# A change to a kernel

A Trainium2 kernel in raw Bass. Each change is traced through the code before it is run; then its result is given, and at the end why.

## The inputs

From the reference program:

~~~python
kernel_name = 'mk_xattn_ffn_d2_seqx_r8_913b9a'
~~~

The reference program's inputs, by name, type and shape:

~~~text
x: float32 [2, 256, 128]
ctx_1024: float32 [2, 512, 128]
mask_SxS2_ik0: int32 [256, 512]
L0_xattn_w_q: float32 [128, 128]
L0_xattn_b_q: float32 [128]
L0_xattn_w_k: float32 [128, 128]
L0_xattn_b_k: float32 [128]
L0_xattn_w_v: float32 [128, 128]
L0_xattn_b_v: float32 [128]
L0_xattn_w_out: float32 [128, 128]
L0_xattn_b_out: float32 [128]
L0_ffn_gate_w: float32 [16, 128]
L0_ffn_gate_bias: float32 [16]
L0_ffn_w1: float32 [16, 96, 128]
L0_ffn_w2: float32 [16, 128, 96]
L0_ffn_w3: float32 [16, 96, 128]
L0_ffn_ws1: float32 [96, 128]
L0_ffn_ws2: float32 [128, 96]
L0_ffn_ws3: float32 [96, 128]
L1_xattn_Wq: float32 [128, 128]
L1_xattn_bq: float32 [128]
L1_xattn_Wk: float32 [128, 128]
L1_xattn_bk: float32 [128]
L1_xattn_Wv: float32 [128, 128]
L1_xattn_bv: float32 [128]
L1_xattn_Wo: float32 [128, 128]
L1_xattn_bo: float32 [128]
L1_xattn_ln_g: float32 [128]
L1_xattn_ln_b: float32 [128]
L1_ffn_gate_w: float32 [128, 8]
L1_ffn_w1: float32 [8, 128, 256]
L1_ffn_b1: float32 [8, 256]
L1_ffn_ln1_g: float32 [8, 256]
L1_ffn_ln1_b: float32 [8, 256]
L1_ffn_w2: float32 [8, 256, 128]
L1_ffn_b2: float32 [8, 128]
L1_ffn_ln_g: float32 [128]
L1_ffn_ln_b: float32 [128]
~~~

## The kernel

This version passes the check below. Parts that the changes do not touch are left out, as marked.

~~~python
from contextlib import ExitStack
import numpy as np
import concourse.bass as bass
from concourse import mybir
F32, BF16, I32 = mybir.dt.float32, mybir.dt.bfloat16, mybir.dt.int32
ALU = mybir.AluOpType
ACT = mybir.ActivationFunctionType
AX = mybir.AxisListType
B, S, S2, D = 2, 256, 512, 128
H, DK = 16, 8
QT, KT = S // 128, S2 // 128
PARTS = 3
STACK = PARTS * PARTS * DK
PAD_ROW, MAX_ROW = 64, 96
Q_ROWS = (slice(0, 64), slice(64, STACK))
MG = 2
ROWS_K = MAX_ROW + MG * PARTS
E0, I0 = 16, 96
T0 = E0 * I0 // 128
E1, H1 = 8, 256
GROUPS0 = 4
HG = 4
NG = H // HG
VW = 32
WIDE = 96
SCALE = float(DK) ** -0.5
EPS = 1e-5
MASKED = -float(2.0 ** 100)
LOWEST = -3.0e38
NOWHERE, TAKEN = 3.3e38, 3.2e38
# ... lines 31 to 36 stand in the diff
PV_LAG = LAG + HG
HEADS = B * H
OUT_COPY_STEP = (PV_LAG + 2, PV_LAG + 3)
OUT_TURN_STEP = (PV_LAG + 5, PV_LAG + 5)
LAST_WINDOW = B * E1 // 2 - 1
# ... lines 42 to 44 left out
COL_B1 = COL_G1 + 2 * E1
NCOLS = COL_B1 + 2 * E1
def attention_ffn_kernel(nc, x, ctxT, mask, maskT, attn_w, cols, rows, gate_bias, ties, ident,
                         gate0, gate1, wg0, wu0, wd0, wsd0, select0, wu1, bu1, wd1, bd1, out):
    ctx = ExitStack()
    with ctx:
# ... lines 51 to 54 left out
        k_bounce = [nc.dram_tensor(f"k_bounce{i}", [PARTS, 128, S2 + APART], BF16, kind="Internal").ap()
# ... lines 56 to 58 left out
        x_sb = sb("x_sb", [128, B, QT, D])
        ctxT_sb = sb("ctxT_sb", [128, B, S2])
        probs = sb("probs", [128, 2 * HG, KT * S])
        mask_q = probs[:, 0, :].bitcast(I32).rearrange("p (t k) -> p t k", t=QT)
        mask_k = probs[:, 1, :].bitcast(I32).rearrange("p (t q) -> p t q", t=KT)
        experts_w = sb("experts_w", [128, 2 * (T0 * 128 + I0) + T0 * D])
        early = sb("early", [128, 4 * (2 * S2 + PARTS * S2 // 2)])
        shared_area = sb("shared_area", [128, T0 * 128])
        aw = sb("aw", [128, 2, 4, 128])
        W_K, W_Q, W_V, W_O = 0, 1, 2, 3
# ... lines 69 to 94 left out
        q_rest = sb("q_rest", [128, S])
        q_part = [sb(f"q_part{b}", [128, PARTS, S], BF16) for b in range(B)]
        k_stack = sb("k_stack", [ROWS_K, B, H, S2], BF16)
# ... lines 98 to 104 left out
        signs = sb("signs", [ROWS_K, MG, 2], BF16)
# ... lines 106 to 121 left out
        norm = {n: [sb(f"norm_{n}{b}", [128, QT, D]) for b in range(B)] for n in ("a0", "f0", "f1")}
# ... lines 123 to 128 left out
        xT["a1n"], xT["f1"] = xT["a0"], xT["f0"]
        REST = D - 1
        xT_one = [sb(f"xT_one{b}", [D, S]) for b in range(B)]
# ... lines 132 to 142 left out
        combine = [[sb(f"combine0{b}", [128, QT, E0]) for b in range(B)], [c[:, :, 0:E1] for c in combine_wide]]
# ... lines 144 to 151 left out
        wu1_last = late(0, E1 * H1, "p (e n) -> p e n", e=E1)
        hn1 = late(12 * S, 2 * QT * 2 * H1, "p (u t e n) -> p u t e n", u=2, t=QT, e=2)
        hid1 = late(12 * S + 2 * QT * 2 * H1, 8 * S, "p (u k s) -> p u k s", u=2, k=4)
        PAIRS0 = T0 // 2 + 1
        st1 = sb("st1", [128, 4, 6])
        mv1 = sb("mv1", [128, 2, 4, 2])
        ve1 = sb("ve1", [128, 4])
# ... lines 159 to 164 stand in the diff
        MISC, OUT = 7, 6
        ld = {n: sem(f"ld_{n}") for n in ("ctx0", "ctx1", "x", "aw0", "aw1", "col", "row", "ident", "mask_q", "mask_k",
                                          "router", "wg0", "wu0", "wd0", "sel", "wu1", "wu1_last", "bu1", "wd1")}
        consts_ready = sem("consts_ready")
# ... lines 169 to 173 left out
        signs_ready = sem("signs_ready")
        k_zeroed = [sem(f"k_zeroed{b}") for b in range(B)]
        q_zeroed = [sem(f"q_zeroed{b}") for b in range(B)]
        k_signed = [sem(f"k_signed{b}") for b in range(B)]
# ... lines 178 to 192 left out
        q_parts = [sem(f"q_parts{i}") for i in range(4)]
# ... lines 194 to 198 left out
        misc_ready = sem("misc_ready")
        misc_free = sem("misc_free")
        for_max = sem("for_max")
        max_done = sem("max_done")
        max_parts = sem("max_parts")
# ... lines 204 to 210 left out
        var_ready = {n: sem(f"var_{n}") for n in norm}
        rstd_ready = {n: sem(f"rstd_{n}") for n in norm}
        normed = {n: sem(f"normed_{n}") for n in norm if n != "out"}
# ... lines 214 to 228 left out
        rstd1_ready = sem("rstd1_ready")
# ... lines 230 to 233 left out
        norm1_done = [sem(f"norm1_done{t}") for t in range(QT)]
# ... lines 235 to 242 left out
        acc_done = sem("acc_done")
# ... lines 244 to 248 left out
        use = {}
# ... lines 250 to 264 left out
        def _(pe):
            mm = pe.matmul
            def misc(name):
                if use:
                    pe.wait_ge(misc_free, len(use))
                use[name] = len(use) + 1
            def k_projection(i):
# ... lines 272 to 274 left out
                mm(bank[:, i, :], aw[:, l, W_K, :], ctxT_sb[:, b, :], start=True, stop=True).then_inc(k_proj, 1)
            def v_projection(i, at):
# ... lines 277 to 281 left out
                for t in range(KT):
                    last = mm(bank[:, at, t * D:(t + 1) * D], ctxT_sb[:, b, t * 128:(t + 1) * 128],
                              aw[:, l, W_V, :], start=True, stop=True)
                last.then_inc(v_proj, 1)
            def transpose_tokens(n, b):
# ... lines 287 to 290 left out
                for t in range(QT):
                    last = pe.transpose(bank[:, MISC, t * 128:(t + 1) * 128], norm[n][b][:, t, :], idf[:, :])
                last.then_inc(misc_ready, 1)
            def q_projection(l, b):
# ... lines 295 to 297 left out
                mm(bank[:, MISC, 0:S], aw[:, l, W_Q, :], xT[n][b][:, :], start=True, stop=True).then_inc(misc_ready, 1)
            def score_rows(n, qt):
                l, b, h = n // HEADS, n % HEADS // H, n % H
                if n == MG and qt == 0:
                    pe.wait_ge(first_stacked, 16 * (PARTS + len(Q_ROWS)))
                if n == HG and qt == 0:
                    pe.wait_ge(second_stacked, 16 * (PARTS + len(Q_ROWS)))
                if n == 2 * HG and qt == 0:
                    pe.wait_ge(k_stacked[0], 16 * PARTS)
                    pe.wait_ge(q_stacked[0], 16 * len(Q_ROWS))
                if l == 1 and h == 0 and qt == 0:
                    pe.wait_ge(k_stacked[B + b], 16 * PARTS)
                    pe.wait_ge(heads_stacked[b], 16 * len(Q_ROWS))
                if l == 1 and h == HG and qt == 0:
                    pe.wait_ge(q_stacked[B + b], 16 * len(Q_ROWS))
                if n == H and qt == 0:
                    pe.wait_ge(k_stacked[1], 16 * PARTS)
                    pe.wait_ge(q_stacked[1], 16 * len(Q_ROWS))
                if n == HEADS and qt == 0:
                    pe.wait_ge(hid0_ready, unit(1, SHARED - 3) + 1)
                if n >= 1:
                    pe.wait_ge(max_done, 2 * (n - 1) + qt + 1)
                mm(bank[:, qt, :], q_stack[0:STACK, b, h, qt * 128:(qt + 1) * 128],
                   k_stack[0:STACK, b, h, :], start=True, stop=True).then_inc(for_max, 1)
            def own_rows(n, qt):
                if n == 0 and qt == 0:
                    pe.wait_ge(own_ready, 1 + MG)
# ... lines 325 to 327 left out
                mm(bank[:, qt, :], q_own[n][:, qt * 128:(qt + 1) * 128], k_whole[:, :], start=True, stop=True)\
                    .then_inc(for_max, 1)
            def keep_busy(at, count):
                for _ in range(count):
                    mm(bank[:, at, :], idb[:, :], k_part[0][:, 0, :], start=True, stop=True)
            def keep_out_busy(count):
                pe.wait_ge(res_ready[2], QT * B)
                keep_busy(OUT, count)
            def max_transpose(g):
                pe.wait_ge(max_parts, g + 1)
# ... lines 338 to 340 left out
                o = bank[:, MISC, 0:S // 2].bitcast(BF16)
                for t in range(QT):
                    last = pe.transpose(o[:, t * 128:(t + 1) * 128], max_part[:, g % 2, t, :], idb[:, :])
                last.then_inc(misc_ready, 1)
            def score_cols(n, kts):
                l, b, h = n // HEADS, n % HEADS // H, n % H
                if kts[0] == 0:
                    if n % MG == 0:
                        pe.wait_ge(max_copied, n // MG + 1)
                    if n == 0:
                        pe.wait_ge(k_signed[0], 2)
                        pe.wait_ge(k_evacuated, 4)
                        pe.wait_ge(mask_ready, 2)
                        pe.wait_ge(v_copied[2], 1)
                    if n == 1:
# ... lines 356 to 362 stand in the diff
                        pe.wait_ge(exp_done, n - 1)
                at = 2 + 2 * (n % 2)
                if l == 0:
                    mm(bank[:, at + kts[0] // 2, :], idb[:, :],
                       bias_k[:, kts[0]:kts[0] + 2, :].rearrange("p t q -> p (t q)"), start=True, stop=False)
                for kt in kts:
                    o = bank[:, at + kt // 2, kt % 2 * S:(kt % 2 + 1) * S]
                    last = mm(o, k_stack[:, b, h, kt * 128:(kt + 1) * 128], q_stack[:, b, h, :],
                              start=(l == 1), stop=(l == 1 or kt == kts[-1]))
                if kts[-1] == KT - 1:
                    last.then_inc(scores_ready, 1)
            def values(g, kt):
# ... lines 375 to 385 left out
                for j in range(HG):
                    h = g % NG * HG + j
                    last = mm(bank[VW * j:VW * (j + 1), OUT, 0:S], v_ext[l][:, b * KT + kt, h * (DK + 1):h * (DK + 1) + VW],
                              probs[:, (g * HG + j) % (2 * HG), kt * S:(kt + 1) * S],
                              start=(kt == 0), stop=(kt == KT - 1))
                if kt == KT - 1:
                    last.then_inc(pv_done, 1)
            def o_transpose(g):
                pe.wait_ge(o_copied, g + 1)
                misc(f"o{g}")
                for t in range(QT):
                    last = pe.transpose(bank[:, MISC, t * 128:(t + 1) * 128], o_sb[:, g % 2, t * 128:(t + 1) * 128], idf[:, :])
                last.then_inc(misc_ready, 1)
            def att_transpose(l, b):
                pe.wait_ge(att_done, NG * (l * B + b + 1))
                misc(f"attT{l}{b}")
                for t in range(QT):
                    last = pe.transpose(bank[:, MISC, t * 128:(t + 1) * 128], att[l][b][:, t, :], idf[:, :])
                last.then_inc(misc_ready, 1)
            def out_projection(l, b):
                pe.wait_ge(attT_done, l * B + b + 1)
                misc(f"out{l}{b}")
                for t in range(QT):
                    last = mm(bank[:, MISC, t * D:(t + 1) * D], attT[l][b][:, t * 128:(t + 1) * 128], aw[:, l, W_O, :],
                              start=True, stop=True)
                last.then_inc(misc_ready, 1)
            def gate_logits(l, b):
# ... lines 413 to 416 left out
                for t in range(QT):
                    last = mm(bank[:, MISC, t * e:(t + 1) * e], xT[n][b][:, t * 128:(t + 1) * 128], w[:, :],
                              start=True, stop=True)
                last.then_inc(misc_ready, 1)
            def combine_transpose(l, b):
# ... lines 422 to 425 left out
                for t in range(QT):
                    if l == 0:
                        o = bank[0:WIDE, 1 if first else MISC, 0:128].bitcast(BF16)
                        last = pe.transpose(o[:, t * 128:(t + 1) * 128], c_part_wide[:, t, :], idb[:, :])
                    else:
                        last = pe.transpose(bank[0:WIDE, MISC, t * 128:(t + 1) * 128], combine_wide[b][:, t, :], idf[:, :])
                last.then_inc(c_turned if first else misc_ready, 1)
            def bias_down1(b):
                pe.wait_ge(c_ready[1], b + 1)
                misc(f"b2{b}")
                for t in range(QT):
                    last = mm(bank[:, MISC, t * D:(t + 1) * D], cT1[b][:, t * 128:(t + 1) * 128], bd1_sb[:, :],
                              start=True, stop=True)
                last.then_inc(misc_ready, 1)
            def spread0(b, i):
# ... lines 441 to 451 left out
                for j in range(2):
                    last = mm(bank[:, at, j * S:(j + 1) * S], sel[:, 2 * i + j, :], c_rows[b][:, :], start=True, stop=True)
                    if at == MISC and j == 0:
                        last.then_inc(misc_ready, 1)
                last.then_inc(c_spread, 1)
            def up0(b, i, tiles=(0, 1)):
# ... lines 458 to 472 left out
                for j in (0,) if shared else tiles:
                    t = 2 * i + j
                    mm(bank[0:m, at + j, 0:S], wg0_sb[:, t * 128:t * 128 + m], xT["f0"][b][:, :], start=True, stop=True)
                    last = mm(bank[0:m, at + j, S:2 * S], wu0_sb[:, t * 128:t * 128 + m], xT["f0"][b][:, :], start=True, stop=True)
                if shared or tiles[-1] == 1:
                    last.then_inc(gu_ready, 1)
            def down0(b, i):
# ... lines 480 to 490 left out
                for j in range(tiles):
                    w = wsd0_sb[:, :] if shared else wd0_sb[:, 2 * i + j, :]
                    for t in range(QT):
                        last = mm(bank[:, OUT, t * D:(t + 1) * D], hid0[0:m, u % 2, j, t * 128:(t + 1) * 128], w,
                                  start=(first and j == 0 and t == 0), stop=(end and j == tiles - 1), skip_group_check=True)
                last.then_inc(down0_done, 1)
            def up1(b, i):
# ... lines 498 to 500 left out
                if w == 0:
                    pe.wait_ge(max_done, 4 * HEADS)
                    pe.wait_ge(wu1_ready, E1)
# ... lines 504 to 507 left out
                for t in range(QT):
                    if w >= 2:
                        pe.wait_ge(norm1_done[t], 2 * (w - 1))
                    o = bank[:, 2 * (w % 2) + t, :]
                    last = mm(o, xT_one[b][:, t * 128:(t + 1) * 128],
                              wu1_sb[:, 2 * i:2 * i + 2, :].rearrange("p e n -> p (e n)"), start=True, stop=True)
                last.then_inc(up1_ready, 1)
            def transpose1(b, i):
                w = b * (E1 // 2) + i
                if w == 0:
                    pe.wait_ge(exp_done, 2 * HEADS)
                for e in range(2):
                    for t in range(QT):
                        pe.wait_ge(norm1_done[t], 2 * w + e + 1)
                    if w >= 1:
                        pe.wait_ge(gelu_done, 4 * (w - 1) + 2 * (e + 1))
                    for half in range(2):
                        for t in range(QT):
                            at = half * S + t * 128
                            last = pe.transpose(bank[:, 4 + e, at:at + 128],
                                                hn1[:, w % 2, t, e, half * 128:(half + 1) * 128], idf[:, :])
                        last.then_inc(tr1_ready, 1)
            def down1(b, i):
                w = b * (E1 // 2) + i
# ... lines 532 to 547 stand in the diff
                        last.then_inc(last_first, 1)
                last.then_inc(down1_done, 1)
            def attention(l, extra):
                for s in range(HEADS + PV_LAG):
                    n, columns = l * HEADS + s, s in head_of_step[l]
                    m = l * HEADS + head_of_step[l].get(s, 0)
# ... lines 554 to 560 stand in the diff
                        max_transpose(l * HEADS // MG + (s - 3) // MG)
                        score_rows(n, 1)
                    if columns and not opened:
                        score_cols(m, range(0, KT // 2))
                        score_cols(m, range(KT // 2, KT))
                    if rows and (opened or not (transposes and at_once)):
                        score_rows(n, 1)
                    if transposes and not at_once:
                        max_transpose(l * HEADS // MG + (s - 3) // MG)
# ... lines 570 to 586 left out
            transpose_tokens("a0", 1)
            own_rows(0, 0)
            own_rows(0, 1)
            q_projection(0, 1)
# ... lines 591 to 602 stand in the diff
                (31, lambda: transpose_tokens("f0", 0)),
                (33, lambda: gate_logits(0, 0)),
                (36, lambda: up0(0, SHARED)),
            ])
# ... lines 607 to 663 left out
            attention(1, [
# ... lines 665 to 670 left out
                (31, lambda: transpose_tokens("f1", 0)),
# ... lines 672 to 675 left out
                (40, lambda: bias_down1(0)),
# ... lines 677 to 685 left out
            transpose_tokens("f1", 1)
# ... lines 687 to 690 left out
            transpose1(0, 3)
            up1(1, 1)
            down1(0, 3)
            transpose1(1, 0)
# ... lines 695 to 705 stand in the diff
        @block.vector
        def _(dve):
            steps = [0]
            def then(ins):
                steps[0] += 1
                ins.then_inc(dve_step, 1)
                dve.wait_ge(dve_step, steps[0])
# ... lines 713 to 715 left out
            tt, ts, copy = dve.tensor_tensor, dve.tensor_scalar, dve.tensor_copy
# ... lines 717 to 721 left out
            def normalise(n, b, src):
                dve.wait_ge(rstd_ready[n], b + 1)
                for t in range(QT):
                    ins = ts(norm[n][b][:, t, :], src[:, t, :], mean_var[n, b][:, t, 0:1], rstd[n, b][:, t:t + 1],
                             ALU.subtract, ALU.mult)
# ... lines 727 to 730 left out
            def xT_copy(n, b):
                dve.wait_ge(misc_ready, use[f"xT_{n}{b}"])
                then(copy(xT[n][b][:, :], bank[:, MISC, 0:S]))
                dve.sem_inc(xT_ready[n], 1)
                dve.sem_inc(misc_free, 1)
            def q_split(l, b):
                i = l * B + b
                c = COL_BQ0
                dve.wait_ge(misc_ready, use[f"q{l}{b}"])
                then(ts(q_part[b][:, 0, :], bank[:, MISC, 0:S], col[:, c:c + 1], None, ALU.add))
# ... lines 741 to 748 stand in the diff
                                         in1=q_part[b][:, 0, :], op0=ALU.add, op1=ALU.subtract).then_inc(q_rest_ready, 1)
                dve.wait_ge(q_rest_ready, b + 1)
                dve.sem_inc(misc_free, 1)
            def q_third(b):
                dve.wait_ge(q_second, b + 1)
                tt(q_part[b][:, 2, :], q_rest[:, :], q_part[b][:, 1, :], ALU.subtract).then_inc(q_parts[B + b], 1)
            def head_max(n, qt):
                dve.wait_ge(for_max, 2 * n + qt + 1)
                g = n // MG
                if g >= 2 and n % MG == 0 and qt == 0:
                    dve.wait_ge(max_parts, g - 1)
                o = row_max[:, g % 2, qt, n % MG:n % MG + 1]
# ... lines 761 to 764 left out
                if n < HEADS:
                    ins = dve.tensor_tensor_reduce(discard[:, qt, :], bank[:, qt, :], bias_q[:, qt, :], 1.0, LOWEST,
                                                   ALU.add, ALU.max, o)
# ... lines 768 to 770 left out
            def divide(g):
                l, b = g // (B * NG), g % (B * NG) // NG
                dve.wait_ge(misc_ready, use[f"o{g}"])
                src = bank[:, MISC, 0:S].rearrange("p (t j v) -> p t j v", t=QT, j=HG)
                then(dve.reciprocal(rden[:, :, :], src[:, :, :, DK]))
                o = att[l][b][:, :, g % NG * HG * DK:(g % NG + 1) * HG * DK].rearrange("p t (j d) -> p t j d", j=HG)
                then(tt(o, src[:, :, :, 0:DK], rden[:, :, :].unsqueeze(3).to_broadcast([128, QT, HG, DK]), ALU.mult))
                dve.sem_inc(att_done, 1)
                dve.sem_inc(misc_free, 1)
            def attT_copy(l, b):
                dve.wait_ge(misc_ready, use[f"attT{l}{b}"])
                then(copy(attT[l][b][:, :], bank[:, MISC, 0:S]))
                dve.sem_inc(attT_done, 1)
                dve.sem_inc(misc_free, 1)
            def add_attention(l, b):
                s = 2 * l
                dve.wait_ge(misc_ready, use[f"out{l}{b}"])
# ... lines 788 to 790 left out
                dve.sem_inc(misc_free, 1)
                if s + 1 == 3:
                    dve.sem_inc(res_ready[3], 1)
# ... lines 794 to 801 left out
            def route0(b, part):
# ... lines 803 to 834 left out
                else:
# ... lines 836 to 846 left out
                    tt(c_part[:, :, 2, :], c_rest[:, :, :], c_part[:, :, 1, :], ALU.subtract).then_inc(combined[0], 1)
            def c_copy(l, b):
# ... lines 849 to 851 left out
                else:
                    dve.wait_ge(misc_ready, use[f"c{l}{b}"])
# ... lines 854 to 857 left out
                dve.sem_inc(c_ready[l], 1)
                if not first:
                    dve.sem_inc(misc_free, 1)
            def gate_shift1(b):
                dve.wait_ge(misc_ready, use[f"gate1{b}"])
# ... lines 863 to 865 left out
                dve.sem_inc(misc_free, 1)
                dve.sem_inc(gate_in, 1)
# ... lines 868 to 894 left out
            def weighed0(b, i):
# ... lines 896 to 900 left out
                if c == MISC:
                    dve.wait_ge(hid0_ready, u + 1)
                    dve.sem_inc(misc_free, 1)
# ... lines 904 to 906 left out
            def add_experts0(b):
                dve.wait_ge(down0_done, (b + 1) * PAIRS0)
                for t in range(QT):
                    ins = tt(res[2][b][:, t, :], bank[:, OUT, t * D:(t + 1) * D], res[1][b][:, t, :], ALU.add)
# ... lines 911 to 914 left out
            def stats1(b, i):
                w = b * (E1 // 2) + i
                dve.wait_ge(up1_ready, w + 1)
                if w >= 2:
                    dve.wait_ge(rstd1_ready, w - 1)
                    for t in range(QT):
                        dve.wait_ge(norm1_done[t], 2 * (w - 1))
                for t in range(QT):
                    for e in range(2):
                        k = 2 * t + e
                        ins = dve.bn_stats(st1[:, k, :], bank[:, 2 * (w % 2) + t, e * H1:(e + 1) * H1])
                        (then if k == 3 else noted)(ins)
                for k in range(4):
                    dve.bn_aggr(mv1[:, w % 2, k, :], st1[:, k, :]).then_inc(var1_ready, 1)
            def normalise1(b, i):
                w = b * (E1 // 2) + i
                dve.wait_ge(rstd1_ready, w + 1)
                if w - 1 in BOTH_ON_ACT:
                    dve.wait_ge(norm1_done[0], 2 * w)
                if w >= 2:
                    dve.wait_ge(tr1_ready, 4 * (w - 1))
                for e in range(2):
                    ts(hn1[:, w % 2, 0, e, :], bank[:, 2 * (w % 2), e * H1:(e + 1) * H1],
                       mv1[:, w % 2, e, 0:1], rs1[:, w % 2, e:e + 1], ALU.subtract, ALU.mult).then_inc(norm1_done[0], 1)
            def start_acc(b):
# ... lines 940 to 945 stand in the diff
                    dve.wait_ge(last_first, 1)
# ... lines 947 to 953 stand in the diff
                        dve.wait_ge(acc_done, 4 * w + QT)
                    elif i >= 1:
                        dve.wait_ge(acc_done, 4 * w)
# ... lines 957 to 963 stand in the diff
                norm_stats("out", b, acc[b])
            def finish(b):
                g = row[:, ROW_NAMES.index("lnf_g"), :]
                o = norm["out"][b]
                dve.wait_ge(var_ready["out"], QT * (b + 1))
                for t in range(QT):
                    ins = dve.scalar_tensor_tensor(out=o[:, t, :], in0=acc[b][:, t, :], scalar=mean_var["out", b][:, t, 0:1],
                                                   in1=g, op0=ALU.subtract, op1=ALU.mult)
# ... lines 972 to 974 left out
                for t in range(QT):
                    dve.scalar_tensor_tensor(out=result[:, b, t, :], in0=o[:, t, :], scalar=rstd["out", b][:, t:t + 1],
                                             in1=res_bias[3][b][:, t, :], op0=ALU.mult, op1=ALU.add).then_inc(stored_ready, 1)
            def attention(l, extra):
                for s in range(HEADS + PV_LAG):
# ... lines 980 to 982 left out
                    if BEGUN <= s < HEADS:
# ... lines 984 to 987 left out
                    if BEGUN <= s < HEADS:
# ... lines 989 to 992 left out
            def first_k_rest():
                dve.wait_ge(ld["col"], 16)
                dve.wait_ge(k_evacuated, 1)
                dve.scalar_tensor_tensor(out=k_rest[0][:, :], in0=bank[:, 0, :], scalar=col[:, COL_BK0:COL_BK0 + 1],
                                         in1=k_part[0][:, 0, :], op0=ALU.add, op1=ALU.subtract).then_inc(k_rest_ready[0], 1)
            def first_k_third():
                dve.wait_ge(k_second, 1)
                tt(k_part[0][:, 2, :], k_rest[0][:, :], k_part[0][:, 1, :], ALU.subtract).then_inc(k_parts[0], 1)
            def first_q_split():
                bias = col[:, COL_BQ0:COL_BQ0 + 1]
                dve.wait_ge(misc_ready, use["q00"])
                then(ts(q_part[0][:, 0, :], bank[:, MISC, 0:S], bias, None, ALU.add))
                dve.sem_inc(q_early, 1)
                then(dve.scalar_tensor_tensor(out=q_rest[:, :], in0=bank[:, MISC, 0:S], scalar=bias,
                                              in1=q_part[0][:, 0, :], op0=ALU.add, op1=ALU.subtract))
                dve.sem_inc(misc_free, 1)
                dve.sem_inc(rest_kept, 1)
                first_k_third()
                then(copy(q_part[0][:, 1, :], q_rest[:, :]))
                dve.sem_inc(q_early, 1)
                tt(q_part[0][:, 2, :], q_rest[:, :], q_part[0][:, 1, :], ALU.subtract).then_inc(q_parts[0], 1)
            dve.memset(k_stack[PAD_ROW:MAX_ROW, 0].bitcast(F32), 0.0).then_inc(k_zeroed[0], 1)
# ... lines 1015 to 1019 left out
            own = idf[MAX_ROW:ROWS_K, MAX_ROW:ROWS_K].rearrange("p (j a) -> p j a", j=MG)
            dve.tensor_reduce(pick[MAX_ROW:ROWS_K, :], own, AX.X, ALU.add).then_inc(picked, 1)
            normalise("a0", 0, x_sb[:, 0])
            dve.wait_ge(picked, 1)
            ts(signs[MAX_ROW:ROWS_K, :, :], pick[MAX_ROW:ROWS_K, :].unsqueeze(2).to_broadcast([ROWS_K - MAX_ROW, MG, 2]),
               -1.0, None, ALU.mult).then_inc(signs_ready, 1)
            first_k_rest()
            heads = idf[:, :].rearrange("p (d h) -> p h d", h=H)
            dve.tensor_reduce(head_of[:, :], heads[:, 0:MG, :], AX.X, ALU.add).then_inc(head_known, 1)
# ... lines 1029 to 1039 left out
            head_max(1, 0)
            head_max(1, 1)
            dve.wait_ge(q_added, 1)
            q_split(0, 1)
# ... lines 1044 to 1049 stand in the diff
                (31.5, lambda: xT_copy("f0", 0)),
                (34, lambda: route0(0, 0)),
                (34, lambda: route0(0, 1)),
                (36, lambda: route0(0, 2)),
# ... lines 1054 to 1093 left out
            attention(1, [
# ... lines 1095 to 1101 left out
                (30.5, lambda: normalise("f1", 0, res[3][0])),
                (31.5, lambda: xT_copy("f1", 0)),
# ... lines 1104 to 1106 left out
                (35, lambda: stats1(0, 0)),
                (36, lambda: c_copy(1, 0)),
                (37, lambda: normalise1(0, 0)),
                (38, lambda: stats1(0, 1)),
# ... lines 1111 to 1114 left out
            stats1(0, 2)
# ... lines 1116 to 1118 left out
            normalise("f1", 1, res[3][1])
            stats1(0, 3)
# ... lines 1121 to 1123 left out
            stats1(1, 0)
            accumulate1(0, 2)
            route1(1, 0)
            route1(1, 1)
# ... lines 1128 to 1141 stand in the diff
            accumulate1(1, 3)
            last_stats(1)
            finish(1)
        @block.scalar
        def _(act):
# ... lines 1147 to 1162 left out
            act.copy(k_stack[PAD_ROW:MAX_ROW, 1].bitcast(F32),
                     zero[PAD_ROW:MAX_ROW, :].unsqueeze(2).to_broadcast([MAX_ROW - PAD_ROW, H, S2 // 2])).then_inc(k_zeroed[1], 1)
            act.wait_ge(ld["col"], 16)
            def v_copy(i, at):
# ... lines 1167 to 1169 left out
                act.copy(v_heads[l][:, b * KT:(b + 1) * KT, :, 0:DK],
                         bank[:, at, :].rearrange("p (t h d) -> p t h d", t=KT, h=H)).then_inc(v_copied[i], 1)
            def first_xT_copy():
                act.wait_ge(misc_ready, use["xT_a00"])
                act.copy(xT["a0"][0][:, :], bank[:, MISC, 0:S]).then_inc(xT_ready["a0"], 1)
                act.wait_ge(xT_ready["a0"], 1)
                act.sem_inc(misc_free, 1)
            k_evacuate(0)
            first_xT_copy()
            act.dma_start(row[:, :, :], rows.to_broadcast([128, len(ROW_NAMES), D])).then_inc(ld["row"], 16)
            def k_sign(b, half):
                n = H // 2
                act.wait_ge(signs_ready, 1)
                pair = signs[MAX_ROW:ROWS_K, :, :].rearrange("p j c -> p (j c)").bitcast(F32)
                act.copy(k_stack[MAX_ROW:ROWS_K, b, half * n:(half + 1) * n].rearrange("p (g j) s -> p g (j s)", j=MG).bitcast(F32)
                         .rearrange("p g (j s) -> p g j s", j=MG),
                         pair.unsqueeze(1).unsqueeze(3).to_broadcast([ROWS_K - MAX_ROW, n // MG, MG, S2 // 2]))\
                    .then_inc(k_signed[b], 1)
# ... lines 1188 to 1200 left out
            def max_copy(g):
                b, h = g % (HEADS // MG) // (H // MG), g % (H // MG) * MG
                act.wait_ge(misc_ready, use[f"max{g}"])
                act.copy(q_stack[MAX_ROW:ROWS_K, b, h:h + MG, :],
                         bank[MAX_ROW:ROWS_K, MISC, 0:S // 2].bitcast(BF16).unsqueeze(1)
                         .to_broadcast([ROWS_K - MAX_ROW, MG, S])).then_inc(max_copied, 1)
                act.wait_ge(max_copied, g + 1)
                act.sem_inc(misc_free, 1)
# ... lines 1209 to 1218 left out
            def o_copy(g):
                act.wait_ge(pv_done, g + 1)
                if g >= 2:
                    act.wait_ge(misc_ready, use[f"o{g - 2}"])
                act.copy(o_sb[:, g % 2, :], bank[:, OUT, 0:S]).then_inc(o_copied, 1)
            def gate_exponential(l, b):
                e, src = (E0, bank[:, MISC, 0:QT * E0].rearrange("p (t e) -> p t e", t=QT)) if l == 0 else \
                    (E1, r_score[:, :, 0:E1])
                if l == 0:
                    act.wait_ge(misc_ready, use[f"gate0{b}"])
# ... lines 1229 to 1236 left out
                if l == 0:
                    act.wait_ge(gate_exp[l], b + 1)
                    act.sem_inc(misc_free, 1)
# ... lines 1240 to 1263 left out
            def normalise1(b, i):
                w = b * (E1 // 2) + i
                act.wait_ge(rstd1_ready, w + 1)
                if w >= 2:
                    act.wait_ge(tr1_ready, 4 * (w - 1))
                if w in BOTH_ON_ACT:
                    act.wait_ge(norm1_done[0], 2 * w)
                for e in range(2):
                    for t in (0, 1) if w in BOTH_ON_ACT else (1,):
                        k = 2 * t + e
                        act.activation(hn1[:, w % 2, t, e, :], bank[:, 2 * (w % 2) + t, e * H1:(e + 1) * H1], ACT.Identity,
                                       bias=shift1[:, w % 2, k:k + 1], scale=rs1[:, w % 2, k:k + 1]).then_inc(norm1_done[t], 1)
            def query_tokens(b):
                act.wait_ge(misc_ready, use[f"xT_a1n{b}"])
# ... lines 1278 to 1280 left out
                act.sem_inc(misc_free, 1)
            def q_first_part(b):
                act.wait_ge(q_written[b], 16 * PARTS)
                act.wait_ge(misc_ready, use[f"q1{b}"])
                act.activation(q_part[b][:, 0, :], bank[:, MISC, 0:S], ACT.Identity, bias=col[:, COL_BQ1:COL_BQ1 + 1])\
                    .then_inc(q_first, 1)
            def q_second_part(b):
                act.wait_ge(q_rest_ready, b + 1)
                act.copy(q_part[b][:, 1, :], q_rest[:, :]).then_inc(q_second, 1)
            def last_tokens():
                act.wait_ge(misc_ready, use["xT_f11"])
                act.copy(xT["f1"][1][:, :], bank[:, MISC, 0:S]).then_inc(xT_ready["f1"], 1)
                act.wait_ge(xT_ready["f1"], B)
                act.sem_inc(misc_free, 1)
            def with_one(b):
                act.wait_ge(xT_ready["f1"], b + 1)
                act.wait_ge(ones_ready, B)
                act.copy(xT_one[b][0:REST, :], xT["f1"][b][0:REST, :]).then_inc(xT_one_ready, 1)
            def gelu1(b, i):
                w = b * (E1 // 2) + i
                if w >= 2:
                    act.wait_ge(down1_done, w - 1)
                for e in range(2):
                    for half in range(2):
                        k = 2 * e + half
                        c = 2 * (2 * i + e) + half
                        act.wait_ge(tr1_ready, 4 * w + 2 * e + 2)
                        act.activation(hid1[:, w % 2, k, :], bank[:, 4 + e, half * S:(half + 1) * S], ACT.Gelu,
# ... lines 1309 to 1316 stand in the diff
            ])
            for i in range(4):
                act.wait_ge(k_written[i], 16)
            silu(0, SHARED)
# ... lines 1321 to 1369 left out
        def _(pool):
            steps = [0]
            def then(ins):
                steps[0] += 1
                ins.then_inc(pool_step, 1)
                pool.wait_ge(pool_step, steps[0])
# ... lines 1376 to 1382 left out
            def add_row(s, b, name):
# ... lines 1384 to 1391 left out
                pool.tensor_tensor(res_bias[s][b][:, :, :], res[s][b], r, ALU.add).then_inc(res_bias_ready[s], 1)
# ... lines 1393 to 1395 left out
            def q_zero(b):
                pool.memset(q_stack[PAD_ROW:MAX_ROW, b].bitcast(F32), 0.0).then_inc(q_zeroed[b], 1)
# ... lines 1398 to 1408 left out
            for l in range(2):
                pool.memset(v_ext[l][:, :, H * (DK + 1):], 0.0).then_inc(v_zeroed[l], 1)
# ... lines 1411 to 1419 left out
            def max_split(g):
                pool.wait_ge(max_done, 2 * MG * (g + 1))
                if g >= 2:
                    pool.wait_ge(misc_ready, use[f"max{g - 2}"])
                m = row_max[:, g % 2, :, :]
                own = max_part[:, g % 2, :, MAX_ROW:ROWS_K].rearrange("p t (j a) -> p t j a", j=MG)
                part = [own[:, :, :, a] for a in range(PARTS)]
                then(pool.tensor_copy(part[0], m))
                then(pool.tensor_tensor(max_rest[:, :, :], m, part[0], ALU.subtract))
                then(pool.tensor_copy(part[1], max_rest[:, :, :]))
                pool.tensor_tensor(part[2], max_rest[:, :, :], part[1], ALU.subtract).then_inc(max_parts, 1)
            def k_split(i, part):
                if part == 0:
                    pool.wait_ge(k_evacuated, i + 1)
                    pool.tensor_tensor(k_rest[i][:, :], k_full[i][:, :], k_part[i][:, 0, :], ALU.subtract)\
# ... lines 1435 to 1438 left out
                else:
                    pool.tensor_tensor(k_part[i][:, 2, :], k_rest[i][:, :], k_part[i][:, 1, :], ALU.subtract)\
                        .then_inc(k_parts[i], 1)
            def less_last_row(e):
                pool.wait_ge(ld["wu1"], 16)
                pool.wait_ge(ld["wu1_last"], 16)
                pool.tensor_tensor(wu1_sb[0:REST, e, :], wu1_sb[0:REST, e, :], wu1_last[0:REST, e, :], ALU.subtract)\
                    .then_inc(wu1_ready, 1)
            def zero_pads():
                pool.memset(sel[:, :, :], 0.0).then_inc(pads_zeroed, 1)
                pool.memset(c_part_wide[:, :, :], 0.0).then_inc(pads_zeroed, 1)
# ... lines 1450 to 1455 stand in the diff
                    for at, f in extra:
                        if at == g:
                            f()
            def own_heads():
                pool.wait_ge(k_rest_ready[0], 1)
                pool.tensor_tensor(k_whole[:, :], k_part[0][:, 0, :], k_rest[0][:, :], ALU.add).then_inc(own_ready, 1)
                pool.wait_ge(head_known, 1)
                pool.wait_ge(rest_kept, 1)
                pool.tensor_tensor(attT[0][0][:, :], q_part[0][:, 0, :], q_rest[:, :], ALU.add).then_inc(q_added, 1)
                pool.wait_ge(q_added, 1)
                for n in range(MG):
                    pool.tensor_scalar(q_own[n][:, :], attT[0][0][:, :], head_of[:, n:n + 1], None, ALU.mult).then_inc(own_ready, 1)
            def last_k_sign():
                n = H // 2
                pool.wait_ge(k_parts[1], 1)
                pool.wait_ge(own_ready, 1 + MG)
                pair = signs[MAX_ROW:ROWS_K, :, :].rearrange("p j c -> p (j c)").bitcast(F32)
                pool.tensor_copy(k_stack[MAX_ROW:ROWS_K, 0, n:H].rearrange("p (g j) s -> p g (j s)", j=MG).bitcast(F32)
                                 .rearrange("p g (j s) -> p g j s", j=MG),
                                 pair.unsqueeze(1).unsqueeze(3).to_broadcast([ROWS_K - MAX_ROW, n // MG, MG, S2 // 2]))\
                    .then_inc(k_signed[0], 1)
                pool.wait_ge(k_signed[0], 2)
            def second_query_pads():
                pool.wait_ge(max_parts, 1)
                q_zero(1)
            own_heads()
            pool.wait_ge(q_parts[0], 1)
            k_split(1, 0)
            k_split(1, 1)
            k_split(1, 2)
            last_k_sign()
            maxima(range(0, HEADS // MG), [
                (0, lambda: second_query_pads()),
                (2, lambda: v_bias(0)),
                (4, lambda: v_bias(1)),
                (5, lambda: zero_pads()),
                (6, lambda: add_row(0, 0, "bo0")),
                (7, lambda: v_bias(2)),
                (8, lambda: v_bias(3)),
                (8, lambda: k_split(2, 0)),
# ... lines 1496 to 1506 left out
            maxima(range(HEADS // MG, 2 * HEADS // MG), [
                (18, lambda: root("a1n", 1)),
                (19, lambda: add_row(2, 1, "bo1")),
                *[(21 + e, lambda e=e: less_last_row(e)) for e in range(E1)],
                (30, lambda: root("f1", 0)),
# ... lines 1512 to 1517 stand in the diff
                if w >= 2:
                    for t in range(QT):
                        pool.wait_ge(norm1_done[t], 2 * (w - 1))
                then(pool.tensor_tensor(rs1[:, w % 2, :], ve1[:, :], minus_half[:, :], ALU.pow))
                pool.tensor_tensor(shift1[:, w % 2, :], minus_mean[:, :], rs1[:, w % 2, :], ALU.mult).then_inc(rstd1_ready, 1)
            root1(0)
            root1(1)
            root1(2)
            root("f1", 1)
            root1(3)
# ... lines 1528 to 1535 stand in the diff
        @block.sync
        def _(sp):
            sp.dma_start(ctxT_sb[:, 0], ctxT[:, 0]).then_inc(ld["ctx0"], 16)
# ... lines 1539 to 1543 left out
            def k_out(i):
                sp.wait_ge(k_parts[i], 1)
                sp.dma_start(k_bounce[i][:, :, 0:S2].rearrange("a p s -> p a s"), k_part[i][:, :, :]).then_inc(k_written[i], 16)
            def k_in(i, heads, signal):
                sp.wait_ge(k_written[i], 16)
                sp.wait_ge(k_zeroed[i % B], 1)
                for a in range(PARTS):
                    sp.dma_start(k_stack[a * PARTS * DK:(a + 1) * PARTS * DK, i % B, heads, :],
                                 k_bounce[i][:, :, 0:S2].rearrange("j (d h) s -> (j d) h s", h=H)[:, heads, :]).then_inc(signal, 16)
            def q_out(i):
                sp.wait_ge(q_parts[i], 1)
                for a in range(PARTS):
                    sp.dma_start(q_bounce[i][:, a].rearrange("a p s -> p a s"), q_part[i % B][:, :, :])\
                        .then_inc(q_written[i], 16)
            def q_in(i, heads, signal):
                sp.wait_ge(q_written[i], 16 * PARTS)
                sp.wait_ge(q_zeroed[i % B], 1)
                for rows in Q_ROWS:
                    sp.dma_start(q_stack[rows, i % B, heads, :],
                                 q_bounce[i].rearrange("i j (d h) s -> (i j d) h s", h=H)[rows, heads, :]).then_inc(signal, 16)
            def first_q_out(parts):
                for i in parts:
                    if i < PARTS - 1:
                        sp.wait_ge(q_early, i + 1)
                    else:
                        sp.wait_ge(q_parts[0], 1)
                    sp.dma_start(q_bounce[0][i].rearrange("a p s -> p a s"),
                                 q_part[0][:, i, :].unsqueeze(1).to_broadcast([128, PARTS, S])).then_inc(q_written[0], 16)
            def later_q_out(b):
                for part, (written, count) in enumerate(((q_first, b + 1), (q_second, b + 1), (q_parts[B + b], 1))):
                    sp.wait_ge(written, count)
                    sp.dma_start(q_bounce[B + b][part].rearrange("a p s -> p a s"),
                                 q_part[b][:, part, :].unsqueeze(1).to_broadcast([128, PARTS, S])).then_inc(q_written[B + b], 16)
# ... lines 1577 to 1593 left out
            sp.dma_start(gbias[:, :], gate_bias.to_broadcast([128, E0])).then_inc(ld["router"], 16)
# ... lines 1595 to 1599 left out
            sp.dma_start(bd1_sb[0:E1, :], bd1).then_inc(ld["wd1"], 16)
# ... lines 1601 to 1610 left out
            sp.dma_start(wu1_last[:, :, :], wu1[REST:D].to_broadcast([D, E1, H1])).then_inc(ld["wu1_last"], 16)
# ... lines 1612 to 1672 left out
~~~

## The check

Each version is built for the chip and then run in the instruction-level simulator with its race detector on. The run must end, and the outputs must be finite and agree with the reference within bounds. A version can fail by a data race, a semaphore race, a deadlock, NaN or inf, wrong values, a read of memory that it has not written, or a refusal by the build. The simulator fills memory that was never written with NaN and refuses most reads of bytes that still belong to an earlier tile.

## Change 1, to the kernel above

~~~diff
--- before.py
+++ after.py
@@ -31,6 +31,7 @@
 APART = 32
 SEL_PIECE = 3
 SEL_STEP = 22
+SIGN_PIECES = 4
 LAG = 5
 BEGUN = 3
 FIRST_LAGS = (3, 3, 4, 4)
@@ -159,6 +160,8 @@
         minus_mean = sb("minus_mean", [128, 4])
         rs1 = sb("rs1", [128, 2, 4])
         shift1 = sb("shift1", [128, 2, 4])
+        def down_bank(w, e):
+            return 2 * (w % 2) + e if w >= LAST_WINDOW - 1 else OUT
         acc = [shared_area[:, (4 + b) * S:(5 + b) * S].rearrange("p (t d) -> p t d", t=QT) for b in range(B)]
         result = x_sb
         bank = ctx.enter_context(nc.psum_tensor("bank", [128, 8, 512], F32))
@@ -356,7 +359,7 @@
                         pe.wait_ge(v_copied[0], 1)
                         pe.wait_ge(v_copied[1], 1)
                     if n == H:
-                        pe.wait_ge(k_signed[1], 2)
+                        pe.wait_ge(k_signed[1], SIGN_PIECES)
                     if n == HEADS:
                         pe.wait_ge(hid0_ready, B * PAIRS0)
                     if n >= 2:
@@ -532,16 +535,16 @@
                 if w == 0:
                     pe.wait_ge(o_copied, 2 * B * NG)
                     pe.wait_ge(ld["wd1"], 32)
-                if w == LAST_WINDOW:
+                if w >= LAST_WINDOW - 1:
                     for t in range(QT):
-                        pe.wait_ge(norm1_done[t], 2 * w)
+                        pe.wait_ge(norm1_done[t], 2 * (w + 1))
                 elif w >= 1:
                     pe.wait_ge(acc_done, 4 * w)
                 for e in range(2):
                     pe.wait_ge(gelu_done, 4 * w + 2 * (e + 1))
                     for t in range(QT):
                         for half in range(2):
-                            last = mm(bank[:, e if w == LAST_WINDOW else OUT, (e * QT + t) * D:(e * QT + t + 1) * D],
+                            last = mm(bank[:, down_bank(w, e), (e * QT + t) * D:(e * QT + t + 1) * D],
                                       hid1[:, w % 2, 2 * e + half, t * 128:(t + 1) * 128],
                                       wd1_sb[:, 2 * (2 * i + e) + half, :], start=(half == 0), stop=(half == 1))
                     if w == LAST_WINDOW and e == 0:
@@ -554,7 +557,7 @@
                     transposes = s % MG == 1 and 0 <= (s - 3) // MG < HEADS // MG
                     at_once = columns and m == n - MG - 1
                     rows = BEGUN <= s < HEADS
-                    opened = l == 0 and s == BEGUN
+                    opened = l == 0 and s < BEGUN + MG
                     if rows:
                         score_rows(n, 0)
                     if transposes and at_once and not opened:
@@ -591,12 +594,13 @@
             own_rows(1, 0)
             own_rows(1, 1)
             v_projection(2, 3)
+            score_rows(2, 0)
             max_transpose(0)
-            score_rows(2, 0)
+            score_rows(2, 1)
             v_projection(3, OUT)
-            score_cols(0, range(0, KT // 2))
-            score_cols(0, range(KT // 2, KT))
-            score_rows(2, 1)
+            for n in range(MG):
+                score_cols(n, range(0, KT // 2))
+                score_cols(n, range(KT // 2, KT))
             attention(0, [
                 (27, lambda: att_transpose(0, 0)),
                 (29, lambda: out_projection(0, 0)),
@@ -695,11 +699,11 @@
             up1(1, 2)
             combine_transpose(1, 1)
             down1(1, 0)
-            bias_down1(1)
             transpose1(1, 1)
             up1(1, 3)
             down1(1, 1)
             transpose1(1, 2)
+            bias_down1(1)
             down1(1, 2)
             transpose1(1, 3)
             down1(1, 3)
@@ -741,8 +745,9 @@
                 then(dve.scalar_tensor_tensor(out=q_rest[:, :], in0=bank[:, MISC, 0:S], scalar=col[:, c:c + 1],
                                               in1=q_part[b][:, 0, :], op0=ALU.add, op1=ALU.subtract))
                 dve.sem_inc(misc_free, 1)
+            def q_split_end(l, b):
                 then(copy(q_part[b][:, 1, :], q_rest[:, :]))
-                tt(q_part[b][:, 2, :], q_rest[:, :], q_part[b][:, 1, :], ALU.subtract).then_inc(q_parts[i], 1)
+                tt(q_part[b][:, 2, :], q_rest[:, :], q_part[b][:, 1, :], ALU.subtract).then_inc(q_parts[l * B + b], 1)
             def q_remainder(b):
                 dve.wait_ge(q_first, b + 1)
                 dve.scalar_tensor_tensor(out=q_rest[:, :], in0=bank[:, MISC, 0:S], scalar=col[:, COL_BQ1:COL_BQ1 + 1],
@@ -940,6 +945,11 @@
                 dve.wait_ge(misc_ready, use[f"b2{b}"])
                 then(tt(acc[b][:, :, :], bank[:, MISC, 0:S].rearrange("p (t d) -> p t d", t=QT), norm["f1"][b][:, :, :], ALU.add))
                 dve.sem_inc(misc_free, 1)
+            def add_bias(b, windows):
+                dve.wait_ge(misc_ready, use[f"b2{b}"])
+                dve.wait_ge(acc_done, 4 * (b * (E1 // 2) + windows))
+                then(tt(acc[b][:, :, :], bank[:, MISC, 0:S].rearrange("p (t d) -> p t d", t=QT), acc[b][:, :, :], ALU.add))
+                dve.sem_inc(misc_free, 1)
             def accumulate1(b, i):
                 w = b * (E1 // 2) + i
                 if w == LAST_WINDOW:
@@ -947,7 +957,7 @@
                 else:
                     dve.wait_ge(down1_done, w + 1)
                 for e in range(2):
-                    at_bank = e if w == LAST_WINDOW else OUT
+                    at_bank = down_bank(w, e)
                     if w == LAST_WINDOW and e == 1:
                         dve.wait_ge(down1_done, w + 1)
                     if e == 1:
@@ -957,7 +967,8 @@
                     for t in range(QT):
                         at = (e * QT + t) * D
                         dve.scalar_tensor_tensor(out=acc[b][:, t, :], in0=bank[:, at_bank, at:at + D],
-                                                 scalar=combine[1][b][:, t, 2 * i + e:2 * i + e + 1], in1=acc[b][:, t, :],
+                                                 scalar=combine[1][b][:, t, 2 * i + e:2 * i + e + 1],
+                                                 in1=(norm["f1"] if b == 1 and w == E1 // 2 and e == 0 else acc)[b][:, t, :],
                                                  op0=ALU.mult, op1=ALU.add).then_inc(acc_done, 1)
             def last_stats(b):
                 dve.wait_ge(acc_done, 4 * (E1 // 2) * (b + 1))
@@ -1044,6 +1055,7 @@
             head_max(2, 0)
             head_max(2, 1)
             attention(0, [
+                (3, lambda: q_split_end(0, 1)),
                 (27.5, lambda: attT_copy(0, 0)),
                 (29.5, lambda: add_attention(0, 0)),
                 (30.5, lambda: normalise("f0", 0, res[1][0])),
@@ -1128,14 +1140,14 @@
             normalise1(1, 0)
             stats1(1, 1)
             accumulate1(0, 3)
-            last_stats(0)
+            stats1(1, 2)
             c_copy(1, 1)
-            stats1(1, 2)
-            start_acc(1)
             accumulate1(1, 0)
             normalise1(1, 2)
+            last_stats(0)
             stats1(1, 3)
             accumulate1(1, 1)
+            add_bias(1, 2)
             normalise1(1, 3)
             finish(0)
             accumulate1(1, 2)
@@ -1309,8 +1321,6 @@
                                        bias=col[:, COL_B1 + c:COL_B1 + c + 1],
                                        scale=col[:, COL_G1 + c:COL_G1 + c + 1]).then_inc(gelu_done, 1)
             attention(0, [
-                (5, lambda: k_sign(1, 0)),
-                (8, lambda: k_sign(1, 1)),
                 *[(SEL_STEP + 2 * p, lambda p=p: sel_cast(p)) for p in range(T0 // SEL_PIECE)],
                 (33, lambda: gate_exponential(0, 0)),
                 (37, lambda: load_table(1, ACT.Silu)),
@@ -1450,6 +1460,17 @@
                 pool.memset(bd1_sb[:, :], 0.0).then_inc(pads_zeroed, 1)
                 for b in range(B):
                     pool.memset(combine_wide[b][:, :, :], 0.0).then_inc(pads_zeroed, 1)
+            def sign_piece(g, piece):
+                n = H // SIGN_PIECES
+                pool.wait_ge(max_parts, g + 1)
+                if piece == 0:
+                    pool.wait_ge(signs_ready, 1)
+                pair = signs[MAX_ROW:ROWS_K, :, :].rearrange("p j c -> p (j c)").bitcast(F32)
+                pool.tensor_copy(k_stack[MAX_ROW:ROWS_K, 1, piece * n:(piece + 1) * n].rearrange("p (g j) s -> p g (j s)", j=MG)
+                                 .bitcast(F32).rearrange("p g (j s) -> p g j s", j=MG),
+                                 pair.unsqueeze(1).unsqueeze(3).to_broadcast([ROWS_K - MAX_ROW, n // MG, MG, S2 // 2]))\
+                    .then_inc(k_signed[1], 1)
+                pool.wait_ge(k_signed[1], piece + 1)
             def maxima(groups, extra):
                 for g in groups:
                     max_split(g)
@@ -1512,6 +1533,8 @@
             ])
             def root1(w):
                 pool.wait_ge(var1_ready, 4 * (w + 1))
+                if w >= 1:
+                    pool.wait_ge(rstd1_ready, w)
                 steps[0] += 1
                 pool.tensor_scalar(ve1[:, :], mv1[:, w % 2, :, 1], EPS, None, ALU.add).then_inc(pool_step, 1)
                 then(pool.tensor_scalar(minus_mean[:, :], mv1[:, w % 2, :, 0], -1.0, None, ALU.mult))
@@ -1528,8 +1551,8 @@
             add_row(3, 0, "lnf_b")
             root1(4)
             root1(5)
+            root1(6)
             root("out", 0)
-            root1(6)
             add_row(3, 1, "lnf_b")
             root1(7)
             root("out", 1)
~~~

### Trace

1. The diff, hunk by hunk.
 - Constant `SIGN_PIECES = 4`.
 - `down_bank(w, e)`: banks `2 * (w % 2) + e` for w ≥ 6, else OUT (6).
 - PE `score_cols`: at n == H, the wait on `k_signed[1]` goes from 2 to 4.
 - PE `down1`: the bank comes from `down_bank`; windows 6 and 7 wait on `norm1_done` at `2 * (w + 1)` in place of `acc_done`.
 - PE `attention`: `opened` covers s < 5 when l = 0.
 - PE prologue: score rows of head 2 go around `max_transpose(0)`, and columns of heads 0 and 1 go before the loop.
 - PE tail: `bias_down1(1)` moves behind `transpose1(1, 2)`.
 - DVE `q_split` is cut in two, with `q_split_end(0, 1)` called at step 3.
 - DVE `add_bias`, `accumulate1` (bank, `in1`), and the tail order.
 - ACT: the two calls `k_sign(1, 0)` and `k_sign(1, 1)` are removed.
 - Pool: `sign_piece` is defined; `root1` gains a wait on `rstd1_ready`; `root1(6)` goes ahead of `root("out", 0)`.

2. `down_bank`. LAST_WINDOW = 2*8//2 - 1 = 7. Window 6 writes banks 0 and 1; window 7 writes banks 2 and 3. `up1` filled exactly these banks: w = 6 at `2 * (w % 2) + t` = 0, 1, and w = 7 at 2, 3. Can the PE overwrite them while they are read? It waits for `norm1_done[t]` ≥ 14 and ≥ 16 for both t; each window adds two per t, so these are the last reads of that window. `bn_stats` reads come earlier, behind `var1_ready` and `rstd1_ready`. Window 6 is read from banks 0 and 1 while window 7 writes 2 and 3; window 7 e = 0 reads bank 2 after `last_first`, while e = 1 writes bank 3. No bank is shared, which matches the bank rule on the Trainium skill's PSUM page.

3. Dropping `acc_done` at window 6. The old wait protected OUT. Window 5 still uses OUT and waits `acc_done` ≥ 20; window 6 no longer writes OUT. hid1 slots stay behind `down1_done` ≥ w - 1 in `gelu1`. This closes.

4. `opened`. FIRST_LAGS (3, 3, 4, 4) put columns of heads 0 and 1 at steps 3 and 4, head 2 at step 6. With BEGUN + MG = 5, steps 3 and 4 skip `score_cols`, and the prologue loop did n = 0, 1. At s = 3, `transposes` holds, m = 0 = n - MG - 1, so `at_once` holds: both `max_transpose` branches are skipped, and group 0 was turned in the prologue. At s = 5, (5-3)//2 = 1: group 1 is turned once. `score_rows(2, 1)` needs `max_done` ≥ 4, met by head_max of heads 0 and 1, which DVE issues ahead. This closes.

5. `q_split_end`. It reads `q_part[1][:, 0, :]` and `q_rest`, both written under `then` in `q_split`; `misc_free` is given after those two reads of bank 7. `q_parts[l * B + b]` = `q_parts[1]`, the same semaphore as before. It closes on the printed lines.

6. Tail of DVE. `accumulate1(1, 0)` at e = 0 takes `norm["f1"][1]` as `in1`, so acc[1] gets its first write there, for both t. `add_bias(1, 2)` waits `acc_done` ≥ 4*(4+2) = 24, which windows 0 to 5 give, the last from `accumulate1(1, 1)` right before it. Window 6 then waits through the chain of `then`. Could PE and DVE lock? PE issues `down1(1, 1)` ahead of `bias_down1(1)`, and DVE needs them in that order. This closes.

7. Pool order. `root1(6)` needs `stats1(1, 2)`, issued ahead of `last_stats(0)`. `root("out", 0)` needs `last_stats(0)`, issued ahead of `stats1(1, 3)`, which `root1(7)` needs. `normalise1(1, 3)` needs `root1(7)` and precedes `finish(0)`. No cycle. The new wait `rstd1_ready` ≥ w in `root1` is met by the Pool's own previous call.

8. Signs of batch 1. Who raises `k_signed[1]`? Before, ACT calls `k_sign(1, 0)` and `k_sign(1, 1)` gave two, matching the old wait of 2. Both are deleted. The replacement is `sign_piece`, which ends with `.then_inc(k_signed[1], 1)`; four calls would give 4. Where is it called? No added line in the diff reads `sign_piece(...)` other than its `def`. The printed Pool list has `second_query_pads`, `v_bias`, `zero_pads`, `add_row`, `k_split`, none of them `sign_piece`.

9. Could the call stand in left-out lines? The hunk headers settle this. The Pool hunk goes 1450 → 1460 and adds 11 lines, an offset of 21. The next goes 1512 → 1533, again 21, so nothing was inserted between, which includes the `maxima` extras at 1496 to 1506. The `root1` hunk adds 2, and 1528 → 1551 is 23, which agrees. Left-out lines are unchanged from a version in which neither `sign_piece` nor its constant was introduced, so they cannot be relied on to call it. `maxima` itself runs only `max_split(g)` and the `extra` list.

10. Any other source of the semaphore? `last_k_sign` raises `k_signed[0]`. A remaining `k_sign(1, ...)` in left-out lines would have pushed the old count past the two that the old wait needed; even then, four would not be reached by anything printed. So `k_signed[1]` stays at 0.

11. Consequence. In layer 0, `score_cols(16, ...)` with kts[0] == 0 meets `if n == H: pe.wait_ge(k_signed[1], SIGN_PIECES)`, that is ≥ 4 against 0. PE stops there. ACT then waits for `scores_ready`, DVE for `for_max`, Pool for `max_done`. The wait is what stops the run before the never-written sign rows 96 to 101 of batch 1 could be read, so no NaN or wrong value comes first.

12. Weighing. The bank moves, the opening order and the tail close on their lines. The stuck wait is met on every schedule, about halfway through layer 0, before any of the changed tail is reached. The forecast is a hang.

Verdict before the run: it deadlocks (chance of passing: 4 in 100).

### Result

The version deadlocked.

~~~text
DeadlockException: Deadlock detected!
simulate(): machine quiescent with 6 timeline(s) still parked — deadlock:
  Core 0: PE is stuck at I-422 (EventSemaphore, just before kernel.py:369): k_signed1 (Sem132) is 0 and must be >= 4. Nothing found on this core adds to it.
  Core 0: PL is stuck at I-3795 (EventSemaphore, just before kernel.py:1437): max_done (Sem185) is 43 and must be >= 44. DVE I-4331 (ISA, kernel.py:771) would add 1, but comes 2 instructions after I-2021, where DVE is stuck; 84 more instructions would add to it.
  Core 0: ACT is stuck at I-3142 (TensorCopy, kernel.py:1216): misc_ready (Sem182) is 15 and must be >= 16. PE I-434 (Matmult, kernel.py:346) would add 1, but comes 10 instructions after I-422, where PE is stuck; 63 more instructions would add to it.
  Core 0: DVE is stuck at I-2021 (EventSemaphore, just before kernel.py:771): for_max (Sem184) is 43 and must be >= 44. PE I-430 (Matmult, kernel.py:323) would add 1, but comes 7 instructions after I-422, where PE is stuck; 84 more instructions would add to it.
  Core 0: SP is stuck at I-4210 (DMACopy, kernel.py:1569): k_parts2 (Sem147) is 0 and must be >= 1. PL I-3803 (TensorTensor, kernel.py:1450) would add 1, but comes 5 instructions after I-3795, where PL is stuck.
~~~

## Trying a fix

Step 8 found this fault: `k_signed1` is 0 against PE's 4, with nothing adding to it, because `sign_piece` is never called. Four Pool calls, in piece order and before `n == H`, must supply it; groups 1 to 4 of the layer-0 `maxima` list do.

~~~diff
--- before.py
+++ after.py
@@ -1508,4 +1508,5 @@
             maxima(range(0, HEADS // MG), [
                 (0, lambda: second_query_pads()),
+                *[(1 + p, lambda p=p: sign_piece(1 + p, p)) for p in range(SIGN_PIECES)],
                 (2, lambda: v_bias(0)),
                 (4, lambda: v_bias(1)),
~~~

Each call follows `max_split` of its own group, so `max_parts` is reachable, and the pieces raise `k_signed[1]` from 0 to 4 while rows of heads below 16 still run. Together they cover all 16 heads of rows 96 to 101. No later PE work is needed for group 4. The remaining risk is the changed tail, not yet run, and left-out lines; its waits and bank use appear to close. Chance of passing: 88 in 100.

The patched version passed the check.

The pass confirms that four calls supply the count PE waits for; the patched version was not run on a chip. The patch cures the fault: the calls also copy the sign rows of all 16 heads of batch 1. It keeps the whole change and gives up none of it. Other groups of the same list would serve, in piece order and early enough for head 16. The changed tail passed with the rest, but no run tested its hunks alone.

## Why change 1 failed

The deciding rule is plain semaphore arithmetic from the code: a wait whose count nothing supplies never ends. Before the change, the two ACT calls `k_sign(1, 0)` and `k_sign(1, 1)` supplied both the sign rows of batch 1 and the count of 2. A chip would be harmed too: by the code, PE would wait for ever there.

The trace in hindsight. The forecast was right, and steps 8 to 11 decided it. The offsets in step 9 are right and showed from the diff that no call was added in the left-out lines.

Step 11 is false in one item: "ACT then waits for `scores_ready`". The message has ACT at `misc_ready`.

Two smaller items are also false, and neither bears on the hang. Step 1 says that windows 6 and 7 wait on `norm1_done` in place of `acc_done`; that holds for window 6 only, since window 7 already waited on `norm1_done` and only its count rose from `2 * w` to `2 * (w + 1)`. Step 5 says that `q_split_end` reads `q_part[1][:, 0, :]`; it reads `q_rest` and `q_part[b][:, 1, :]`, which it has just written under `then`.

Step 4 rested partly on `head_of_step`, whose construction is left out. The failing run got past the opening steps but did not reach the tail of steps 2, 6 and 7. The patched version ran through that tail and passed.

To carry over. When a change moves a producer to another engine and raises the waiter's count, find the call sites of the new function, not just its definition, and count their increments against the wait. Hunk-header offsets show whether a left-out region could have gained the call.
